# A change to a kernel

A Trainium2 kernel in Tile. Each change is traced through the code before it is run; then its result is given, and at the end why.

## The inputs

From the reference program:

~~~python
kernel_name = 'mk_adj_seq_d2_adj_256_48dfc1'
~~~

The reference program's inputs, by name, type and shape:

~~~text
x: float32 [64, 256, 256]
adj: int32 [64, 256, 256]
L0_gnn_W1: float32 [256, 256]
L0_gnn_a1: float32 [512, 1]
L0_gnn_W2: float32 [256, 256]
L0_gnn_a2: float32 [512, 1]
L0_gnn_w_ff1: float32 [256, 1024]
L0_gnn_b_ff1: float32 [1024]
L0_gnn_w_ff2: float32 [1024, 256]
L0_gnn_b_ff2: float32 [256]
L0_gnn_g_ln1: float32 [256]
L0_gnn_b_ln1: float32 [256]
L0_gnn_g_ln2: float32 [256]
L0_gnn_b_ln2: float32 [256]
L1_gnn_Wq: float32 [256, 256]
L1_gnn_bq: float32 [256]
L1_gnn_Wk: float32 [256, 256]
L1_gnn_bk: float32 [256]
L1_gnn_Wv: float32 [4, 256, 256]
L1_gnn_bv: float32 [4, 256]
L1_gnn_Wo: float32 [256, 256]
L1_gnn_bo: float32 [256]
L1_gnn_W1: float32 [256, 1024]
L1_gnn_b1: float32 [1024]
L1_gnn_W2: float32 [1024, 256]
L1_gnn_b2: float32 [256]
L1_gnn_g1: float32 [256]
L1_gnn_beta1: float32 [256]
L1_gnn_g2: float32 [256]
L1_gnn_beta2: float32 [256]
~~~

## The kernel

This version passes the check below. Parts that the changes do not touch are left out, as marked.

~~~python
import math
from contextlib import ExitStack
import concourse.bass as bass
import concourse.tile as tile
from concourse import mybir
from concourse.masks import make_identity
from concourse._compat import with_exitstack
F32 = mybir.dt.float32
I32 = mybir.dt.int32
AF = mybir.ActivationFunctionType
ALU = mybir.AluOpType
AX = mybir.AxisListType
PSUM = bass.MemoryType.PSUM
P = 128
NEG = -9000000000000000.0
ALPHA = 0.2
# ... lines 17 to 26 left out
):
    nc = tc.nc
    B, N, F = x.shape
    FF = g_wf1.shape[1]
    NR = t_Wv.shape[0]
    H = 8
    DH = F // H
    KB = F // P
    FB = FF // P
    NB = N // P
    G = 2
    T = G * NB
    TN = G * N
    HPB = P // DH
    assert F == 256 and N == 256 and TN == 512 and DH == 32
    const = ctx.enter_context(tc.tile_pool(name="gconst", bufs=1))
    io = ctx.enter_context(tc.tile_pool(name="gio", bufs=2))
    work = ctx.enter_context(tc.tile_pool(name="gwork", bufs=2))
    psum = ctx.enter_context(tc.tile_pool(name="gpsum", bufs=1, space=PSUM))
    ctx.enter_context(nc.allow_non_contiguous_dma(reason="vectors, once"))
    def bank(name):
        return psum.tile([P, 512], F32, tag="g", name=name, bufs=3)
# ... lines 49 to 80 left out
        wt = work.tile([P, KB, F], F32, tag="h1", name=f"{name}wt", bufs=1)
# ... lines 82 to 98 left out
    wf1, wf2 = weight(g_wf1, "wf1"), weight(g_wf2, "wf2")
    bf1 = column(g_bf1, "bf1")
    lg1, lb1 = column(g_g1, "lg1"), column(g_b1, "lb1")
    lg2, lb2 = column(g_g2, "lg2"), column(g_b2, "lb2")
    rg1, rb1, rg2, rb2 = row(g_g1, "rg1"), row(g_b1, "rb1"), row(g_g2, "rg2"), row(g_b2, "rb2")
    rbf2, rbo, rbt2 = row(g_bf2, "rbf2"), row(t_bo, "rbo"), row(t_b2, "rbt2")
    wq, wk, wo = weight(t_Wq, "wq"), weight(t_Wk, "wk"), weight(t_Wo, "wo")
    bq, bk = column(t_bq, "bq"), column(t_bk, "bk")
# ... lines 107 to 111 left out
    b1 = column(t_b1, "b1")
    lg3, lb3 = column(t_g1, "lg3"), column(t_be1, "lb3")
    rg3, rb3, rg4, rb4 = row(t_g1, "rg3"), row(t_be1, "rb3"), row(t_g2, "rg4"), row(t_be2, "rb4")
# ... lines 115 to 117 left out
    def to_features(src, name, scale=None, shift=None):
        dst = work.tile([P, KB, TN], F32, tag="hT", name=name, bufs=3)
        for k in range(KB):
            ps = bank(f"{name}p{k}")
            for t in range(T):
                nc.tensor.transpose(ps[:, t * P:(t + 1) * P], src[:, t, k * P:(k + 1) * P], ident)
            if scale is None:
                nc.vector.tensor_copy(dst[:, k, :], ps)
            else:
                nc.vector.tensor_scalar(dst[:, k, :], ps, scale[:, k:k + 1], shift[:, k:k + 1],
                                        op0=ALU.mult, op1=ALU.add)
        return dst
    def adjacency(u, af):
        aT, off = [], []
# ... lines 132 to 137 left out
            a = work.tile([P, NB * N], F32, tag="aT", name=f"aT{u}_{b}", bufs=4)
# ... lines 139 to 144 left out
    def gat_weighted(u, l, hT, weights, off):
        we, wa = weights
        name = f"{u}_{l}"
        rows = bank(f"rows{name}")
        for k in range(KB):
            nc.tensor.matmul(rows, wa[:, k, :], hT[:, k, :], start=(k == 0), stop=(k == KB - 1))
        wh = work.tile([P, T, F + 1], F32, tag="wh", name=f"wh{name}")
# ... lines 152 to 164 left out
        rz = work.tile([P, T], F32, tag="rz", name=f"rz{name}")
        for b in range(G):
# ... lines 167 to 171 left out
            for t in range(b * NB, (b + 1) * NB):
                nc.scalar.activation(s[:, t, :], s[:, t, :], AF.Exp, bias=nm[:, t:t + 1],
                                     accum_out=z[:, t:t + 1])
# ... lines 175 to 179 left out
    def add_blocks(u, name, y, res, b, lhs, rhs, n):
        ps = bank(f"{name}{u}_{b}")
        for i in range(NB):
            t = b * NB + i
            for k in range(n):
                nc.tensor.matmul(ps[:, i * F:(i + 1) * F], lhs(t, k), rhs(b, k),
                                 start=(k == 0), stop=(k == n - 1))
        bt = slice(b * NB, (b + 1) * NB)
        nc.vector.tensor_tensor(y[:, bt, :].rearrange("p t f -> p (t f)"), ps,
                                res[:, bt, :].rearrange("p t f -> p (t f)"), ALU.add)
    def normed(u, l, y):
        st = work.tile([P, T, 6], F32, tag="st", name=f"st{u}_{l}")
        mv = work.tile([P, T, 2], F32, tag="mv", name=f"mv{u}_{l}")
        ve = work.tile([P, T], F32, tag="ve", name=f"ve{u}_{l}")
        rs = work.tile([P, T], F32, tag="rs", name=f"rs{u}_{l}")
        for t in range(T):
            nc.vector.bn_stats(st[:, t, :], y[:, t, :])
            nc.vector.bn_aggr(mv[:, t, :], st[:, t, :])
        nc.vector.tensor_scalar(ve, mv[:, :, 1], EPS, None, op0=ALU.add)
        nc.gpsimd.tensor_tensor(rs, ve, mhalf, ALU.pow)
        for t in range(T):
            nc.vector.tensor_scalar(y[:, t, :], y[:, t, :], mv[:, t, 0:1], rs[:, t:t + 1],
                                    op0=ALU.subtract, op1=ALU.mult)
        return y
    def affine(u, l, xn, g, b):
        r = work.tile([P, T, F], F32, tag="res", name=f"res{u}_{l}")
        nc.gpsimd.tensor_mul(r, xn, g[:, None, :].to_broadcast([P, T, F]))
        nc.gpsimd.tensor_add(r, r, b[:, None, :].to_broadcast([P, T, F]))
        return r
    def feed_forward(u, l, hT, wi, bi, func, wo_, res):
        h1 = work.tile([P, FB, TN], F32, tag="h1", name=f"h1{u}_{l}", bufs=1)
# ... lines 211 to 221 left out
    def attention(u, hT, aT):
        qk = []
# ... lines 224 to 232 left out
        q, k_ = qk
# ... lines 234 to 245 left out
        def weighted(b, h):
            m, a = divmod(h, HPB)
            hp = slice(a * DH, (a + 1) * DH)
# ... lines 249 to 258 left out
            for i in range(NB):
                nc.scalar.activation(e[:, i, :], ps[:, i, :], AF.Exp, bias=nm[:, 0, i:i + 1],
                                     scale=isd, accum_out=nm[:, 1, i:i + 1])
# ... lines 262 to 264 left out
        def applied(b, h, e, po):
            m, a = divmod(h, HPB)
            hp = slice(a * DH, (a + 1) * DH)
# ... lines 268 to 295 left out
    with tc.For_i(0, B // G, 1) as at:
        u = "g"
        xs, af = load(at)
        aT, off = adjacency(u, af)
        hT = to_features(xs, f"xT{u}")
        att, whs = gat_weighted(u, 0, hT, gat1, off)
        hT = work.tile([P, KB, TN], F32, tag="hT", name=f"gT{u}", bufs=3)
# ... lines 303 to 318 left out
        hT = to_features(xn, f"h1T{u}", lg1, lb1)
# ... lines 320 to 322 left out
        hT = to_features(xn, f"h2T{u}", lg2, lb2)
# ... lines 324 to 330 left out
        hT = to_features(xn, f"h3T{u}", lg3, lb3)
# ... lines 332 to 344 left out
):
    nc = tc.nc
    B, N, F = x.shape
    FF = g_wf1.shape[1]
    H = 8
    DH = F // H
    KB = F // P
    FB = FF // P
    NB = N // P
    G = 2
    T = G * NB
    TN = G * N
    NG = B // G
    HPB = P // DH
    WX = F + 4
    WH = F + 2
    assert F == 256 and N == 256 and TN == 512 and DH == 32
    const = ctx.enter_context(tc.tile_pool(name="const", bufs=1))
    io = ctx.enter_context(tc.tile_pool(name="io", bufs=2))
    work = ctx.enter_context(tc.tile_pool(name="work", bufs=2))
    psum = ctx.enter_context(tc.tile_pool(name="psum", bufs=1, space=PSUM))
    ctx.enter_context(nc.allow_non_contiguous_dma(reason="vectors, once"))
    def bank(name):
        return psum.tile([P, 512], F32, tag="g", name=name, bufs=6)
    Q = P // 32
    def load_x(u):
        xq = io.tile([P, KB, TN], F32, tag="xq", name=f"xq{u}", bufs=1)
        xu = x[G * u:G * (u + 1)].rearrange("b (n r) (k q c) -> q k r (b n) c", r=32, k=KB, c=32)
        for q in range(Q):
            for k in range(KB):
                nc.sync.dma_start(xq[q * 32:(q + 1) * 32, k, :].rearrange("r (n c) -> r n c", c=32), xu[q, k])
        g[u].update(xq=xq)
    def load_rows(u):
        y = io.tile([P, T, F], F32, tag="y", name=f"y{u}", bufs=4)
        nc.sync.dma_start(y, x[G * u:G * (u + 1)].rearrange("b (c p) f -> p (b c) f", p=P))
        g[u].update(y=y)
    def load_adjacency(u):
        aq = io.tile([P, T, N], I32, tag="aq", name=f"aq{u}", bufs=1)
        au = adj[G * u:G * (u + 1)].rearrange("b (n r) (j q c) -> q b r j n c", r=32, j=NB, c=32)
        for q in range(Q):
            for b in range(G):
                nc.sync.dma_start(
                    aq[q * 32:(q + 1) * 32, b * NB:(b + 1) * NB, :].rearrange("r j (n c) -> r j n c", c=32),
                    au[q, b])
        g[u].update(aq=aq)
    def load_first():
        h1 = work.tile([P, FB, TN], F32, tag="h1", name="first", bufs=1)
# ... lines 392 to 405 left out
    lowg = const.tile([P, T], F32, name="lowg")
# ... lines 407 to 414 left out
    def columns(vs, name, queue, tag):
        ns = [v.shape[0] // P for v in vs]
        rows = work.tile([P, KB, TN], F32, tag=tag, name=f"{name}r", bufs=1)[:, 0, 0:P]
        t = const.tile([P, sum(ns)], F32, name=name)
        at, views = 0, []
# ... lines 420 to 423 left out
        ps = bank(f"{name}p")
# ... lines 425 to 433 left out
    def gat_weights():
        w1s = work.tile([P, KB, F], F32, tag="hT", name="gw1")
        nc.scalar.dma_start(w1s, g_W1.rearrange("(c p) f -> p c f", p=P))
        w2e = work.tile([P, KB, WX], F32, tag="wh", name="gw2e")
# ... lines 438 to 466 left out
    wf1, wf2 = weight(g_wf1, "wf1"), weight(g_wf2, "wf2")
    lg1, lb1, bf1, lg2, lb2, bq, bk, lg3, lb3, b1 = columns(
        (g_g1, g_b1, g_bf1, g_g2, g_b2, t_bq, t_bk, t_g1, t_be1, t_b1), "cols", nc.scalar, "q")
    rg1, rb1, rg2, rb2 = row(g_g1, "rg1"), row(g_b1, "rb1"), row(g_g2, "rg2"), row(g_b2, "rb2")
    wq, wk, wo = weight(t_Wq, "wq"), weight(t_Wk, "wk"), weight(t_Wo, "wo")
# ... lines 472 to 478 left out
    rg3, rb3, rg4, rb4 = row(t_g1, "rg3"), row(t_be1, "rb3"), row(t_g2, "rg4"), row(t_be2, "rb4")
    def seven(w, name):
        h = FF // 2
        a11, a12, a21, a22 = (w[:, k, o * h:(o + 1) * h] for o in range(2) for k in range(2))
        s1, s2, s4 = (const.tile([P, h], F32, name=f"{name}s{n}") for n in (1, 2, 4))
        nc.gpsimd.tensor_tensor(s1, a21, a22, ALU.add)
        nc.gpsimd.tensor_tensor(s2, s1, a11, ALU.subtract)
        nc.gpsimd.tensor_tensor(s4, a12, s2, ALU.subtract)
        nc.gpsimd.tensor_tensor(a21, a11, a21, ALU.subtract)
        return a11, a12, a22, s1, s2, a21, s4
    def seven_out(w, name):
        h = F // 2
        b11, b12, b21, b22 = (w[:, k * FB // 2:(k + 1) * FB // 2, o * h:(o + 1) * h]
                              for k in range(2) for o in range(2))
        t1, t2, t4 = (const.tile([P, FB // 2, h], F32, name=f"{name}t{n}") for n in (1, 2, 4))
        nc.gpsimd.tensor_tensor(t1, b12, b11, ALU.subtract)
        nc.gpsimd.tensor_tensor(t2, b22, t1, ALU.subtract)
        nc.gpsimd.tensor_tensor(t4, b21, t2, ALU.subtract)
        nc.gpsimd.tensor_tensor(b12, b22, b12, ALU.subtract)
        return b11, b21, b22, t1, t2, b12, t4
    def shifted(w, blocks, shift, bias, name):
        ps = bank(f"{name}sp{blocks[0]}")
        for f in blocks:
            for k in range(KB):
                nc.tensor.matmul(ps[:, f:f + 1], w[:, k, f * P:(f + 1) * P], shift[:, k:k + 1],
                                 start=(k == 0), stop=(k == KB - 1))
        fs = slice(blocks[0], blocks[-1] + 1)
        nc.vector.tensor_tensor(bias[:, fs], bias[:, fs], ps[:, fs], ALU.add)
# ... lines 507 to 519 stand in the diff
            scaled(w, lg2)
        yield
        ps = bank("rbvp")
        for k in range(KB):
            nc.tensor.matmul(ps, lb2[:, k:k + 1].to_broadcast([P, P]), wv[:, k].rearrange("p r f -> p (r f)"),
                             start=(k == 0), stop=(k == KB - 1))
        nc.vector.tensor_tensor(rbv, rbv, ps, ALU.add)
        scaled(wv.rearrange("p c r f -> p c (r f)"), lg2)
        shifted(w1, range(FB // 2), lb3, b1, "b1")
        yield
        shifted(w1, range(FB // 2, FB), lb3, b1, "b1")
        scaled(w1, lg3)
        w1s.extend(seven(w1, "w1"))
        w2s.extend(seven_out(w2, "w2"))
        yield
    fold = folding()
    rows = work.tile([P, T, 2 * F], F32, tag="v", name="rows", bufs=1)
    for n, (rb, v) in enumerate(((rb1, g_bf2), (rb2, t_bo), (rb3, t_b2))):
        nc.gpsimd.tensor_add(rb, rb, row(v, None, rows[:, n, :F]))
    mark = {}
    def behind(*names):
        stack = ExitStack()
        for n in names:
            stack.enter_context(tc.issue_after(mark[n].ins))
        return stack
    def to_features(src, name):
        dst = work.tile([P, KB, TN], F32, tag="hT", name=name)
        for k in range(KB):
            ps = bank(f"{name}p{k}")
            for t in range(T):
                nc.tensor.transpose(ps[:, t * P:(t + 1) * P], src[:, t, k * P:(k + 1) * P], ident)
            (nc.vector.tensor_copy if k else nc.scalar.copy)(dst[:, k, :], ps)
        return [dst[:, k] for k in range(KB)]
    def adjacency(u, aq):
        aT = work.tile([P, T, N], I32, tag="aT", name=f"aT{u}")
        nc.vector.transpose(aT.rearrange("p t n -> p (t n)"), aq.rearrange("p t n -> p (t n)"))
        return aT
    def normed_features(u, l, xn, natural=False, queues=(nc.sync,)):
        yt = work.tile([P, Q, KB, T, 32], F32, tag="yt", name=f"yt{u}_{l}", bufs=1)
# ... lines 559 to 563 left out
            hT = work.tile([P, KB, TN], F32, tag="hT", name=f"hT{u}_{l}")
# ... lines 565 to 570 left out
        hT = work.tile([P, Q, KB, T, 32], F32, tag="hT", name=f"hT{u}_{l}")
# ... lines 572 to 581 left out
    def early_first(z):
        d = g[z]
        d["aT"] = work.tile([P, T, N], I32, tag="aT", name=f"aT{z}")
        for b in range(G):
# ... lines 586 to 590 left out
            nc.scalar.copy(d["aT"][:, b * NB:(b + 1) * NB, :].rearrange("p t n -> p (t n)"), ps)
        d["xT"] = to_features(d["y"], f"xT{z}")
    def checked(u, aq):
        a = aq.rearrange("p t n -> p (t n)")
        nc.vector.scalar_tensor_tensor(a, a, 1.0, a, op0=ALU.subtract, op1=ALU.mult,
                                       accum_out=other[:, u:u + 1])
    def projected(u, hT, blocks, xp):
        if xp is None:
            xp = work.tile([P, T, WX], F32, tag="wh", name=f"xp{u}")
        for t in blocks:
            ps = bank(f"xpp{u}_{t}")
# ... lines 602 to 604 left out
            nc.scalar.copy(xp[:, t, :], ps[:, :WX])
        return xp
    def score_rows(u, l, wh, c):
        rows = bank(f"rows{u}_{l}")
        for t in range(T):
# ... lines 610 to 637 stand in the diff
        for t in blocks:
            b, i = divmod(t, NB)
            ps = bank(f"hpp{u}_{t}")
            for j in range(NB):
                nc.tensor.matmul(ps[:, :WH], s[:, b * NB + j, i * P:(i + 1) * P],
                                 xp[:, b * NB + j, :WH], start=(j == 0), stop=(j == NB - 1))
            nc.scalar.copy(hp[:, t, :WH], ps[:, :WH])
        return hp
    def add_blocks(u, name, y, b, lhs, rhs, n):
        ps = bank(f"{name}{u}_{b}")
        for i in range(NB):
            t = b * NB + i
            for k in range(n):
                nc.tensor.matmul(ps[:, i * F:(i + 1) * F], lhs(t, k), rhs(b, k),
                                 start=(k == 0), stop=(k == n - 1))
        yb = y[:, b * NB:(b + 1) * NB, :].rearrange("p t f -> p (t f)")
        mark["summed"] = nc.vector.tensor_tensor(yb, ps, yb, ALU.add)
    def normed(u, l, y, blocks=range(T)):
        applied_norm(y, *norm(u, l, y, blocks))
# ... lines 657 to 663 stand in the diff
        for t in blocks:
            nc.vector.bn_stats(st[:, t, :], y[:, t, :])
            nc.vector.bn_aggr(mv[:, t, :], st[:, t, :])
        nc.gpsimd.tensor_scalar(rs[:, bt], mv[:, bt, 1], EPS, 0.0, op0=ALU.add, op1=ALU.add)
        nc.gpsimd.tensor_tensor(rs[:, bt], rs[:, bt], mhalf[:, bt], ALU.pow)
        if l == 3:
            nc.gpsimd.tensor_add(high[:, bt], high[:, bt], mv[:, bt, 0])
        return blocks, mv, rs, nm
    def applied_norm(y, blocks, mv, rs, nm):
        bt = slice(blocks[0], blocks[0] + len(blocks))
        nc.vector.scalar_tensor_tensor(nm[:, bt], mv[:, bt, 0], -1.0, rs[:, bt],
                                       op0=ALU.mult, op1=ALU.mult)
        for t in blocks:
            mark["normed"] = nc.scalar.activation(y[:, t, :], y[:, t, :], AF.Identity,
                                                  bias=nm[:, t:t + 1], scale=rs[:, t:t + 1])
# ... lines 679 to 685 stand in the diff
            return tt[:, n * N:(n + 1) * N].rearrange("p (t a r) -> p t a r", t=NB, r=32)
        def sub(n, x_, y_):
            nc.vector.tensor_tensor(moving(n), x_, y_, ALU.subtract)
        sub(0, quarter[0][1], quarter[0][0])
        sub(1, quarter[1][1], moving(0))
        sub(2, quarter[1][1], quarter[0][1])
        sub(3, quarter[1][0], moving(1))
        halves = range(2)
# ... lines 694 to 700 stand in the diff
                nc.tensor.matmul(ps[:, i * N:(i + 1) * N], w_[:, f * P:(f + 1) * P], m,
                                 start=first and i == 0, stop=True,
                                 skip_group_check=True)
        def pair(ps):
            return ps.rearrange("p (f n) -> p f n", f=2)
        def copied(h, o, b, ps):
            mark["copied"] = nc.scalar.copy(out(h, o, b), pair(ps))
        def added(h, o, b):
            mark["added"] = nc.vector.tensor_tensor(out(h, o, b), pair(one[h]), out(h, o, b), ALU.add)
# ... lines 710 to 716 stand in the diff
            n, h = name[0], "ab".index(name[1])
            if n == "2":
                two[h] = bank(f"h1b{u}_{l}_{h}")
                product(two[h], h, a12, quarter[1][0], True)
                copied(h, 0, 0, two[h])
            elif n == "1":
                one[h] = bank(f"h1a{u}_{l}_{h}")
                product(one[h], h, a11, quarter[0][0], True)
                added(h, 0, 0)
            elif n == "5":
                product(two[h], h, s1, moving(0), True)
                copied(h, 1, 1, two[h])
                mark["fifth"] = mark["copied"]
            elif n == "3":
                product(two[h], h, s4, quarter[1][1], False)
                copied(h, 0, 1, two[h])
            elif n == "6":
                product(one[h], h, s2, moving(1), False)
# ... lines 735 to 741 stand in the diff
            elif n == "s":
                done(h, 1, 1)
            else:
                product(one[h], h, a22, moving(3), False)
                done(h, 1, 0, one[h])
        def steps(names):
# ... lines 748 to 822 stand in the diff
        wvf = wv.rearrange("p c r f -> p c (r f)")
        for t in blocks:
            ps = bank(f"vp{u}_{t}")
            for k in range(KB):
                nc.tensor.matmul(ps, hT[k][:, t * P:(t + 1) * P], wvf[:, k, :],
                                 start=(k == 0), stop=(k == KB - 1))
            nc.vector.tensor_tensor(v[:, t, :], ps, rbv, ALU.add)
        return v
    isd = 1.0 / math.sqrt(DH)
    def weighted(u, b, m, q, k_, aT):
        n = f"{u}_{b}_{m}"
        ps = [bank(f"sp{n}_{a}") for a in range(HPB)]
        for j in range(NB):
            j0 = b * N + j * P
            for a in range(HPB):
                hp = slice(a * DH, (a + 1) * DH)
                nc.tensor.matmul(ps[a][:, j * N:(j + 1) * N], k_[hp, m, j0:j0 + P],
                                 q[hp, m, b * N:(b + 1) * N], start=True, stop=True)
        e = work.tile([P, HPB, NB * N], F32, tag="e", name=f"e{n}")
        ea = work.tile([P, HPB, NB * N], F32, tag="ea", name=f"ea{n}")
        ab = aT[:, b * NB:(b + 1) * NB, :].rearrange("p t n -> p (t n)")
        for a in range(HPB):
            mark[f"exp{b * KB + m}"] = nc.scalar.activation(e[:, a, :], ps[a], AF.Exp, scale=isd)
        return b, m, ab, e, ea
    def masked(b, m, ab, e, ea, pairs=(0, 2)):
        for a in pairs:
            nc.vector.tensor_tensor(ea[:, a:a + 2, :], e[:, a:a + 2, :],
                                    ab[:, None, :].to_broadcast([P, 2, NB * N]), ALU.mult)
    def node_sums(b, m, ab, e, ea):
        es = work.tile([P, HPB, N], F32, tag="es", name=f"es_{b}_{m}")
        mark[f"summed{b * KB + m}"] = nc.vector.tensor_add(es, e[:, :, 0:N], e[:, :, N:2 * N])
        return e, ea, es
    def applied(b, m, v, e, ea, es, po, zo):
        terms = [(j, v[:, b * NB + j, r * F + m * P:r * F + (m + 1) * P], w)
                 for r, w in ((0, e), (1, ea)) for j in range(NB)]
        for n, (j, vs, w) in enumerate(terms):
            for a in range(HPB):
                hp = slice(a * DH, (a + 1) * DH)
                nc.tensor.matmul(po[hp, m * N:(m + 1) * N], vs[:, hp], w[:, a, j * N:(j + 1) * N],
                                 start=(n == 0), stop=(n == len(terms) - 1))
        for a in range(HPB):
# ... lines 864 to 870 stand in the diff
        nc.gpsimd.tensor_add(low, low, rq)
        nc.vector.transpose(rz.rearrange("p (n r) -> p n r", r=32),
                            rq[:, :, None].to_broadcast([P, KB * N // 32, 32]))
        mark[f"divided{b}"] = nc.vector.tensor_tensor(
            oT[:, :, b * N:(b + 1) * N], po.rearrange("p (m n) -> p m n", m=KB),
            rz.rearrange("p (m n) -> p m n", m=KB), ALU.mult)
    def early(z):
        d = g[z]
        xT = work.tile([P, KB, TN], F32, tag="hT", name=f"xT{z}")
        nc.vector.transpose(xT.rearrange("p k n -> p (k n)"), d["xq"].rearrange("p k n -> p (k n)"))
        d["xT"] = [xT[:, k] for k in range(KB)]
    def early_adjacency(z):
        g[z]["aT"] = adjacency(z, g[z]["aq"])
# ... lines 884 to 931 stand in the diff
        affine(y[:, bt, :], rg4, rb4)
        b = slice(G * u + bt.start // NB, G * u + bt.stop // NB)
        nc.sync.dma_start(out[b].rearrange("b (c p) f -> p (b c) f", p=P), y[:, bt, :])
    def finish(u, y, b):
        normed(u, 3, y, range(b * NB, (b + 1) * NB))
        stored(u, y, slice(b * NB, (b + 1) * NB))
    def first_hidden(x_):
        X = g[x_]
        hT = X["hT"]
        if x_ == 0:
# ... lines 942 to 957 stand in the diff
        def scores(n):
            e[n] = weighted(y_, *quads[n], q, k_, Y["aT"])
        def masks(n, *pairs):
            masked(*e[n], *pairs)
        def totals(n):
            e[n] = node_sums(*e[n])
        def sums(n):
            b, m = quads[n]
            if m == 0:
                acc[b] = [psum.tile([P, 512], F32, tag=t_, name=f"{t_}{y_}_{b}") for t_ in ("po", "zo")]
# ... lines 968 to 974 stand in the diff
        def first(names, ends=0):
            if X:
                steps(names)
# ... lines 978 to 988 stand in the diff
            steps = first_hidden(x_) if X else None
            scores(1)
            if Z:
                early(z)
            masks(1)
            totals(1)
            piece()
            sums(0)
            first("2a 1a 5a", 1)
            scores(2)
            sums(1)
            shares(0)
            first("3a 6a", 1)
            masks(2, (0,))
            first("2b 1b")
            masks(2, (2,))
            first("5b 7a 3b ra 6b")
            totals(2)
            first("4a 7b")
            scores(3)
# ... lines 1009 to 1109 stand in the diff
        affine(g[0]["y"], rg1, rb1)
        load_x(2)
# ... lines 1112 to 1120 stand in the diff
        for u in range(NG):
            turn(u, u + 1, u + 2)
    c = work.tile([P, 4], F32, tag="mv", name="checks")
    for n, v in enumerate((low, lowg, high, other)):
        nc.vector.tensor_reduce(c[:, n:n + 1], v, AX.X, ALU.add)
    s = work.tile([P, 1], F32, tag="ve", name="checked")
    nc.vector.tensor_reduce(s, c[:, 0:3], AX.X, ALU.add)
# ... lines 1128 to 1130 left out
    nc.vector.tensor_tensor(good[:, 0:1], good[:, 0:1], good[:, 1:2], ALU.mult)
    ps = bank("goodp")
    nc.tensor.matmul(ps[:1, :1], good[:, 0:1], ones[:, 0:1], start=True, stop=True)
    nc.vector.tensor_scalar(bad, ps[:1, :1], -1.0, float(P), op0=ALU.mult, op1=ALU.add)
# ... lines 1135 to 1150 left out
def kernel(**inputs):
# ... lines 1152 to 1156 left out
    for name in _INS:
        a = _np.ascontiguousarray(inputs[name])
        arrays[f"in_{name}_dram"] = a
        args.append(nc.dram_tensor(f"in_{name}_dram", a.shape, mybir.dt.from_np(a.dtype), kind="ExternalInput").ap())
    shape = inputs["x"].shape
    args.append(nc.dram_tensor("out_0_dram", shape, F32, kind="ExternalOutput").ap())
# ... lines 1163 to 1166 left out
~~~

## The check

Each version is built for the chip and then run in the instruction-level simulator with its race detector on. The run must end, and the outputs must be finite and agree with the reference within bounds. A version can fail by a data race, a semaphore race, a deadlock, NaN or inf, wrong values, a read of memory that it has not written, or a refusal by the build. The simulator fills memory that was never written with NaN and refuses most reads of bytes that still belong to an earlier tile. Tile gives a tile its slot at its first write; tiles of one tag take their slots in the order in which the code first writes them, while other ready work may be reordered; a deadlock over slots is found when the kernel is built.

## Change 1, to the kernel above

~~~diff
--- before.py
+++ after.py
@@ -507,13 +507,14 @@
     def scaled(w, scale):
         for k in range(KB):
             nc.gpsimd.tensor_scalar(w[:, k], w[:, k], scale[:, k:k + 1], 1.0, op0=ALU.mult, op1=ALU.mult)
-    wf1s, w1s, w2s = [], [], []
+    wf1s, wf2s, w1s, w2s = [], [], [], []
     def folding():
         shifted(wf1, range(FB // 2), lb1, bf1, "bf1")
         yield
         shifted(wf1, range(FB // 2, FB), lb1, bf1, "bf1")
         scaled(wf1, lg1)
         wf1s.extend(seven(wf1, "wf1"))
+        wf2s.extend(seven_out(wf2, "wf2"))
         yield
         for w, bias, name in ((wq, bq, "bq"), (wk, bk, "bk")):
             shifted(w, range(KB), lb2, bias, name)
@@ -610,28 +611,37 @@
             nc.tensor.transpose(rows[:, t * P:(t + 1) * P],
                                 wh[:, t, c:c + 1].to_broadcast([P, P]), ident)
         return rows
-    def gat_softmax(u, l, wh, rows, c, aT):
-        name = f"{u}_{l}"
-        s = (work.tile([P, T, N], F32, tag="s", name=f"s{name}", bufs=1) if u > 1 else
-             work.tile([P, 2 * T, N], F32, tag="e", name=f"s{name}")[:, :T])
-        z = work.tile([P, T], F32, tag="z", name=f"z{name}")
-        for b in range(G):
+    class Softmax:
+        def __init__(s, u, l, wh, rows, c):
+            s.u, s.wh, s.rows, s.c = u, wh, rows, c
+            s.s = (work.tile([P, T, N], F32, tag="s", name=f"s{u}_{l}", bufs=1) if u > 1 else
+                   work.tile([P, 2 * T, N], F32, tag="e", name=f"s{u}_{l}")[:, :T])
+            s.z = work.tile([P, T], F32, tag="z", name=f"z{u}_{l}")
+        def block(s, b):
+            return s.s[:, b * NB:(b + 1) * NB, :].rearrange("p t n -> p (t n)")
+        def scores(s, b):
             for t in range(b * NB, (b + 1) * NB):
-                nc.scalar.activation(s[:, t, :], rows[:, b * N:(b + 1) * N], AF.Identity,
-                                     bias=wh[:, t, c:c + 1])
-            sb = s[:, b * NB:(b + 1) * NB, :].rearrange("p t n -> p (t n)")
-            nc.vector.scalar_tensor_tensor(sb, sb, ALPHA, sb, op0=ALU.mult, op1=ALU.max)
-            nc.scalar.activation(sb, sb, AF.Exp)
+                nc.scalar.activation(s.s[:, t, :], s.rows[:, b * N:(b + 1) * N], AF.Identity,
+                                     bias=s.wh[:, t, s.c:s.c + 1])
+            nc.vector.scalar_tensor_tensor(s.block(b), s.block(b), ALPHA, s.block(b), op0=ALU.mult, op1=ALU.max)
+        def exp(s, b):
+            nc.scalar.activation(s.block(b), s.block(b), AF.Exp)
+        def masks(s, b):
             for t in range(b * NB, (b + 1) * NB):
-                nc.vector.scalar_tensor_tensor(s[:, t, :], s[:, t, :], 1.0, aT[:, t, :],
-                                               op0=ALU.mult, op1=ALU.mult,
-                                               accum_out=z[:, t:t + 1])
-        nc.vector.reciprocal(z, z)
-        nc.gpsimd.tensor_add(lowg, lowg, z)
-        return s, z
-    def scaled_rows(wh, z, w):
-        for t in range(T):
-            mark["scaled"] = nc.scalar.activation(wh[:, t, :w], wh[:, t, :w], AF.Copy, scale=z[:, t:t + 1])
+                nc.vector.scalar_tensor_tensor(s.s[:, t, :], s.s[:, t, :], 1.0, g[s.u]["aT"][:, t, :],
+                                               op0=ALU.mult, op1=ALU.mult, accum_out=s.z[:, t:t + 1])
+        def shares(s):
+            nc.vector.reciprocal(s.z, s.z)
+            nc.gpsimd.tensor_add(lowg, lowg, s.z)
+        def all(s):
+            for b in range(G):
+                s.scores(b)
+                s.exp(b)
+                s.masks(b)
+            s.shares()
+        def scaled(s, w):
+            for t in range(T):
+                nc.scalar.activation(s.wh[:, t, :w], s.wh[:, t, :w], AF.Copy, scale=s.z[:, t:t + 1])
     def gat_first(u, s, xp, hp=None, blocks=range(T)):
         if hp is None:
             hp = work.tile([P, T, WX], F32, tag="wh", name=f"hp{u}")
@@ -657,7 +667,7 @@
     def norm(u, l, y, blocks=range(T)):
         n, t0 = f"{u}_{l}_{blocks[0]}", blocks[0]
         bt = slice(t0, t0 + len(blocks))
-        st = work.tile([P, T, 6], F32, tag="st", name=f"st{n}")
+        st = work.tile([P, T, 6], F32, tag="st", name=f"st{n}", bufs=1)
         mv = work.tile([P, T, 2], F32, tag="mv", name=f"mv{n}")
         rs = work.tile([P, T], F32, tag="rs", name=f"rs{n}")
         nm = work.tile([P, T], F32, tag="nm", name=f"nm{n}")
@@ -679,7 +689,7 @@
     def affine(y, g_, b_):
         nc.vector.tensor_mul(y, y, g_[:, None, :].to_broadcast(list(y.shape)))
         nc.vector.tensor_add(y, y, b_[:, None, :].to_broadcast(list(y.shape)))
-    def hidden_seven(u, l, hT, w, bi, func, h1, tt):
+    def hidden_seven(u, l, hT, w, bi, func, d, tt):
         a11, a12, a22, s1, s2, s3, s4 = w
         quarter = [[hT[k][:, b * NB:(b + 1) * NB] for b in range(G)] for k in range(KB)]
         def moving(n):
@@ -694,7 +704,7 @@
         one, two = ([None, None] for _ in halves)
         def out(h, o, b):
             f = o * FB // 2 + 2 * h
-            return h1[:, f:f + 2, b * N:(b + 1) * N]
+            return d["h1"][:, f:f + 2, b * N:(b + 1) * N]
         def product(ps, h, w_, m, first):
             for i in range(2):
                 f = 2 * h + i
@@ -710,7 +720,7 @@
         def done(h, o, b, ps=None):
             for i in range(2):
                 f = o * FB // 2 + 2 * h + i
-                y = h1[:, f, b * N:(b + 1) * N]
+                y = d["h1"][:, f, b * N:(b + 1) * N]
                 nc.scalar.activation(y, y if ps is None else ps[:, i * N:(i + 1) * N], func,
                                      bias=bi[:, f:f + 1])
         def step(name):
@@ -735,7 +745,7 @@
                 added(h, 0, 1)
             elif n == "r":
                 for f in range(2 * h, 2 * h + 2):
-                    nc.scalar.activation(h1[:, f, :], h1[:, f, :], func, bias=bi[:, f:f + 1])
+                    nc.scalar.activation(d["h1"][:, f, :], d["h1"][:, f, :], func, bias=bi[:, f:f + 1])
             elif n == "7":
                 product(one[h], h, s3, moving(2), False)
                 added(h, 1, 1)
@@ -748,75 +758,55 @@
             for name in names.split():
                 step(name)
         return steps
-    def hidden_out_block(u, l, y, h1, wo_, t):
-        b, i = divmod(t, NB)
-        if i == 0:
-            hidden_ps[u, l] = bank(f"yfp{l}_{u}_{b}")
-        ps = hidden_ps[u, l]
-        for k in range(FB):
-            nc.tensor.matmul(ps[:, i * F:(i + 1) * F], h1[:, k, t * P:(t + 1) * P], wo_[:, k, :],
-                             start=(k == 0), stop=(k == FB - 1))
-        if i == NB - 1:
-            yb = y[:, b * NB:(b + 1) * NB, :].rearrange("p t f -> p (t f)")
-            nc.vector.tensor_tensor(yb, ps, yb, ALU.add)
-    def hidden_out_seven(u, l, y, h1, w, s1, s2, s3, s4):
-        b11, b21, b22, t1, t2, t3, t4 = w
-        K2, F2 = FB // 2, F // 2
-        a11, a12, a21, a22 = (h1[:, k * K2:(k + 1) * K2, b * N:(b + 1) * N]
-                              for b in range(2) for k in range(2))
-        nc.vector.tensor_tensor(s1, a21, a22, ALU.add)
-        nc.vector.tensor_tensor(s2, s1, a11, ALU.subtract)
-        nc.vector.tensor_tensor(s4, a12, s2, ALU.subtract)
-        mark["quarters"] = nc.vector.tensor_tensor(s3, a11, a21, ALU.subtract)
-        def product(ps, a, w_, first):
+    class HiddenOut:
+        def __init__(s, u, l, y, h1, w, sums):
+            K2 = FB // 2
+            s.n, s.y, s.w, s.s = f"{l}_{u}", y, w, sums
+            s.a = [h1[:, k * K2:(k + 1) * K2, b * N:(b + 1) * N] for b in range(2) for k in range(2)]
+            s.ps = {}
+        def sums(s, *which):
+            a11, a12, a21, a22 = s.a
+            s1, s2, s3, s4 = s.s
+            for n in which:
+                o, x_, y_, op = ((s1, a21, a22, ALU.add), (s2, s1, a11, ALU.subtract),
+                                 (s3, a11, a21, ALU.subtract), (s4, a12, s2, ALU.subtract))[n - 1]
+                mark["quarters"] = nc.vector.tensor_tensor(o, x_, y_, op)
+        def product(s, n):
+            b11, b21, b22, t1, t2, t3, t4 = s.w
+            K2, F2 = FB // 2, F // 2
+            if n in (1, 2, 5):
+                s.ps[n] = bank(f"yf{n}_{s.n}")
+            for old, new in ((1, 6), (6, 7), (7, 4), (5, 3)):
+                if n == new:
+                    s.ps[n] = s.ps[old]
+            a, w_ = {1: (s.a[0], b11), 2: (s.a[1], b21), 5: (s.s[0], t1), 6: (s.s[1], t2),
+                     3: (s.s[3], b22), 7: (s.s[2], t3), 4: (s.a[3], t4)}[n]
             for i in range(NB):
                 for k in range(K2):
-                    nc.tensor.matmul(ps[:, i * F2:(i + 1) * F2], a[:, k, i * P:(i + 1) * P], w_[:, k, :],
-                                     start=first and i == 0 and k == 0, stop=True, skip_group_check=True)
-        def added(b, o, ps):
-            yq = y[:, b * NB:(b + 1) * NB, o * F2:(o + 1) * F2]
-            nc.vector.tensor_tensor(yq, ps[:, :F].rearrange("p (i f) -> p i f", i=NB), yq, ALU.add)
-        n = f"{l}_{u}"
-        one = bank(f"yf1{n}")
-        product(one, a11, b11, True)
-        added(0, 0, one)
-        yield
-        two = bank(f"yf3{n}")
-        product(two, s1, t1, True)
-        added(1, 1, two)
-        yield
-        ps = bank(f"yf2{n}")
-        product(ps, a12, b21, True)
-        added(0, 0, ps)
-        yield
-        product(one, s2, t2, False)
-        added(0, 1, one)
-        yield
-        product(two, s4, b22, False)
-        added(0, 1, two)
-        yield
-        product(one, s3, t3, False)
-        added(1, 1, one)
-        yield
-        product(one, a22, t4, False)
-        added(1, 0, one)
-        yield
-    hidden_ps = {}
-    def hidden_out(u, l, y, h1, wo_):
-        for t in range(T):
-            hidden_out_block(u, l, y, h1, wo_, t)
-    def queries_keys(u, hT):
-        qk = []
-        for w, c, name in ((wq, bq, "q"), (wk, bk, "k")):
-            d = work.tile([P, KB, TN], F32, tag=name, name=f"{name}{u}", bufs=1)
-            for m in range(KB):
-                ps = bank(f"{name}p{u}_{m}")
-                for k in range(KB):
-                    nc.tensor.matmul(ps, w[:, k, m * P:(m + 1) * P], hT[k],
-                                     start=(k == 0), stop=(k == KB - 1))
-                nc.scalar.activation(d[:, m, :], ps, AF.Identity, bias=c[:, m:m + 1])
-            qk.append(d)
-        return qk
+                    nc.tensor.matmul(s.ps[n][:, i * F2:(i + 1) * F2], a[:, k, i * P:(i + 1) * P], w_[:, k, :],
+                                     start=n in (1, 2, 5) and i == 0 and k == 0, stop=True,
+                                     skip_group_check=True)
+        def add(s, n):
+            b, o = {1: (0, 0), 2: (0, 0), 5: (1, 1), 6: (0, 1), 3: (0, 1), 7: (1, 1), 4: (1, 0)}[n]
+            F2 = F // 2
+            yq = s.y[:, b * NB:(b + 1) * NB, o * F2:(o + 1) * F2]
+            nc.vector.tensor_tensor(yq, s.ps[n][:, :F].rearrange("p (i f) -> p i f", i=NB), yq, ALU.add)
+        def __call__(s, *which):
+            for n in which:
+                s.product(n)
+                s.add(n)
+    def out_sums(u, l):
+        return [work.tile([P, HPB, NB * N], F32, tag=t, name=f"{t}q{u}_{l}")[:, :, i * N:(i + 1) * N]
+                for t in ("e", "ea") for i in range(2)]
+    def projection(u, hT, name, w, c):
+        d = work.tile([P, KB, TN], F32, tag=name, name=f"{name}{u}", bufs=1)
+        def step(m):
+            ps = bank(f"{name}p{u}_{m}")
+            for k in range(KB):
+                nc.tensor.matmul(ps, w[:, k, m * P:(m + 1) * P], hT[k],
+                                 start=(k == 0), stop=(k == KB - 1))
+            nc.scalar.activation(d[:, m, :], ps, AF.Identity, bias=c[:, m:m + 1])
+        return d, step
     def values(u, hT, blocks, v=None):
         if v is None:
             v = work.tile([P, T, 2 * F], F32, tag="v", name=f"v{u}", bufs=1)
@@ -864,7 +854,7 @@
             nc.tensor.matmul(zo[a * DH:(a + 1) * DH, m * N:(m + 1) * N], ones, es[:, a, :],
                              start=True, stop=True)
     def divided(u, b, po, zo, oT):
-        rz = work.tile([P, KB * N], F32, tag="rz", name=f"rz{u}_{b}", bufs=1)
+        rz = work.tile([P, KB * N], F32, tag="s" if u < NG - 1 else "yt", name=f"rz{u}_{b}", bufs=1)
         rq = work.tile([P, KB * N // 32], F32, tag="rq", name=f"rq{u}_{b}")
         nc.vector.transpose(rz, zo)
         nc.vector.reciprocal(rq, rz.rearrange("p (n r) -> p n r", r=32)[:, :, 0])
@@ -884,48 +874,42 @@
     def project(z, blocks=range(T)):
         d = g[z]
         d["xp"] = projected(z, d["xT"], blocks, d.get("xp"))
-    def first_rows(z):
-        g[z]["rows"] = score_rows(z, 0, g[z]["xp"], F + 2)
+    def first_scores(z):
+        d = g[z]
+        d["m"] = Softmax(z, 0, d["xp"], score_rows(z, 0, d["xp"], F + 2), F + 3)
+    def second_scores(z):
+        d = g[z]
+        d["m"] = Softmax(z, 1, d["hp"], score_rows(z, 1, d["hp"], F), F + 1)
     def first_softmax(z):
+        first_scores(z)
+        g[z]["m"].all()
+        g[z]["m"].scaled(WH)
+    def second_softmax(z):
+        second_scores(z)
+        g[z]["m"].all()
+        g[z]["m"].scaled(F)
+    def first_sums(z, blocks=range(T)):
         d = g[z]
-        d["s"], d["z"] = gat_softmax(z, 0, d["xp"], d["rows"], F + 3, d["aT"])
-    def first_scaled(z):
-        scaled_rows(g[z]["xp"], g[z]["z"], WH)
-    def first_scores(z):
-        first_rows(z)
-        first_softmax(z)
-        first_scaled(z)
-    def second_rows(z):
-        g[z]["rows"] = score_rows(z, 1, g[z]["hp"], F)
-    def second_softmax(z):
+        d["hp"] = gat_first(z, d["m"].s, d["xp"], None if blocks[0] == 0 else d["hp"], blocks)
+    def second_sums(z):
         d = g[z]
-        d["s"], d["z"] = gat_softmax(z, 1, d["hp"], d["rows"], F + 1, d["aT"])
-        scaled_rows(d["hp"], d["z"], F)
-    def second_scores(z):
-        second_rows(z)
-        second_softmax(z)
-    def second_sums(x_, on_tensor=False):
-        d = g[x_]
-        s, hp, y = d["s"], d["hp"], d["y"]
         for b in range(G):
-            add_blocks(x_, "ygp", y, b,
-                       lambda t, k: s[:, t // NB * NB + k, t % NB * P:(t % NB + 1) * P],
-                       lambda b, k: hp[:, b * NB + k, :F], NB)
-        normed(x_, 0, y)
-        if on_tensor:
-            next(fold)
-        d["hT"] = to_features(y, f"h1T{x_}") if on_tensor else normed_features(x_, 0, y)
+            add_blocks(z, "ygp", d["y"], b,
+                       lambda t, k: d["m"].s[:, t // NB * NB + k, t % NB * P:(t % NB + 1) * P],
+                       lambda b, k: d["hp"][:, b * NB + k, :F], NB)
     left = []
-    def out_pieces(u, y, h1, last):
+    def out_pieces(u, y, h1):
         if u == NG - 2:
             s = [work.tile([P, T, N], F32, tag="s", name=f"sq{u}", bufs=1),
                  work.tile([P, T, WX], F32, tag="wh", name=f"wq{u}")[:, :, :N]]
             s += [io.tile([P, T, N], F32, tag=t, name=f"sq{u}_{t}", bufs=1) for t in ("xq", "aq")]
         else:
-            s = [work.tile([P, HPB, NB * N], F32, tag=t, name=f"{t}q{u}")[:, :, i * N:(i + 1) * N]
-                 for t in ("e", "ea") for i in range(2)]
-        for n, _ in enumerate(hidden_out_seven(u, 1, y, h1, w2s, *s)):
-            if last and n in (4, 6):
+            s = out_sums(u, 1)
+        end = HiddenOut(u, 1, y, h1, w2s, s)
+        end.sums(1, 2, 4, 3)
+        for n, p in enumerate((1, 5, 2, 6, 3, 7, 4)):
+            end(p)
+            if n in (4, 6):
                 finish(u, y, n // 6)
             yield
     def stored(u, y, bt):
@@ -942,16 +926,17 @@
             hT = [h.rearrange("p (t a r) -> p t a r", t=T, r=32) for h in hT]
         X["h1"] = work.tile([P, FB, TN], F32, tag="h1", name=f"h1{x_}_0", bufs=1)
         tt = work.tile([P, Q, KB, T, 32], F32, tag="yt", name=f"tt{x_}_0", bufs=1)
-        return hidden_seven(x_, 0, hT, wf1s, bf1, AF.Relu, X["h1"],
+        return hidden_seven(x_, 0, hT, wf1s, bf1, AF.Relu, X,
                             tt.rearrange("p q k t r -> p (q k t r)"))
     def piece():
         if left:
             next(left[0], None)
     def turn(y_, x_, z):
         Y, X, Z = (g.get(u) for u in (y_, x_, z))
-        hT = Y["hT"]
-        q, k_ = queries_keys(y_, hT)
+        hT, y = Y["hT"], Y["y"]
         quads = [(b, m) for b in range(G) for m in range(KB)]
+        q, query = projection(y_, hT, "q", wq, bq)
+        k_, key = projection(y_, hT, "k", wk, bk)
         oT = q
         acc = [None] * G
         e = {}
@@ -968,7 +953,6 @@
             applied(b, m, v, *e.pop(n), *acc[b])
         def shares(b):
             divided(y_, b, *acc[b], oT)
-        y = Y["y"]
         def out_(b):
             add_blocks(y_, "yop", y, b, lambda t, k: oT[:, k, t * P:(t + 1) * P],
                        lambda b, k: wo[:, k, :], KB)
@@ -978,11 +962,21 @@
             else:
                 for _ in range(ends):
                     piece()
-        scores(0)
-        if z + 1 < NG:
-            load_x(z + 1)
-        with tc.manual_schedule(engines={getattr(mybir.EngineType, n) for n in
-                                         ("PE", "SP", "DVE", "Activation")[:4 if X else 2]}):
+        order = tc.manual_schedule(engines={getattr(mybir.EngineType, n) for n in
+                                            ("PE", "SP", "DVE", "Activation")[:3]})
+        with order:
+            query(0)
+            query(1)
+            if X:
+                applied_norm(X["y"], *X.pop("n"))
+            key(0)
+            key(1)
+            if X:
+                X["hT"] = normed_features(x_, 0, X["y"])
+                affine(X["y"], rg1, rb1)
+            scores(0)
+            if z + 1 < NG:
+                load_x(z + 1)
             masks(0)
             totals(0)
             v = values(y_, hT, range(T))
@@ -1009,101 +1003,146 @@
             first("sa rb sb", 2)
             masks(3)
             totals(3)
-            sums(2)
-            last = norm(waiting[0][0], 3, waiting[0][1]) if waiting else None
             if Z:
                 project(z, range(0, T // 2))
             first("4b")
+            sums(2)
             sums(3)
+            last = norm(waiting[0][0], 3, waiting[0][1]) if waiting else None
             shares(1)
             out_(0)
             piece()
             if Z:
                 project(z, range(T // 2, T))
+            if X:
+                out = HiddenOut(x_, 0, X["y"], X["h1"], wf2s, out_sums(x_, 0))
+                out.sums(1, 2)
             out_(1)
             if Z:
-                first_rows(z)
+                first_scores(z)
             if waiting:
                 applied_norm(waiting[0][1], *last)
-            normed(y_, 2, y)
+            n = norm(y_, 2, y)
+            if X:
+                out.product(1)
+                out.sums(4, 3)
+            applied_norm(y, *n)
             if Z:
                 early_adjacency(z)
-        if X:
-            hT = normed_features(y_, 2, y, queues=(nc.sync, nc.scalar))
-        if Z:
-            with behind("transposed", "placed"):
-                first_softmax(z)
-        if X:
-            affine(X["y"], rg1, rb1)
-        else:
-            piece()
-            hT = to_features(y, f"h3T{y_}")
-            hT = [h.rearrange("p (t a r) -> p t a r", t=T, r=32) for h in hT]
-        affine(y, rg3, rb3)
-        if X:
-            hidden_out(x_, 0, X["y"], X["h1"], wf2)
-        h1 = work.tile([P, FB, TN], F32, tag="h1", name=f"h1{y_}_1", bufs=1)
-        tt = work.tile([P, HPB, NB * N], F32, tag="e", name=f"tt{y_}_1")
-        second = hidden_seven(y_, 1, hT, w1s, b1, AF.Gelu, h1, tt.rearrange("p a n -> p (a n)"))
-        second("2a 1a 2b 1b 5a 5b")
-        if Z:
-            with behind("copied"):
-                first_scaled(z)
-        second("3a 3b 6a ra 6b rb")
-        if Z:
-            Z["hp"] = gat_first(z, Z["s"], Z["xp"], None, range(0, T // 2))
-        second("7a sa 7b sb")
-        if Z:
-            gat_first(z, Z["s"], Z["xp"], Z["hp"], range(T // 2, T))
-        second("4a 4b")
-        if X:
-            with behind("fifth"):
-                normed(x_, 1, X["y"])
-            X["hT"] = (normed_features(x_, 1, X["y"], natural=True) if Z
-                       else to_features(X["y"], f"h2T{x_}"))
-        if Z:
+            if X:
+                out.product(2)
+                hT = normed_features(y_, 2, y, queues=(nc.sync, nc.scalar))
+                out.add(1)
+                out.add(2)
+            else:
+                piece()
+                hT = to_features(y, f"h3T{y_}")
+                hT = [h.rearrange("p (t a r) -> p t a r", t=T, r=32) for h in hT]
+                affine(y, rg3, rb3)
+            if X:
+                out(5)
+            if Z:
+                Z["m"].scores(0)
+            if X:
+                out(6)
+            if Z:
+                Z["m"].scores(1)
+                Z["m"].exp(0)
+                Z["m"].exp(1)
+            if X:
+                out(3)
+            tt = work.tile([P, HPB, NB * N], F32, tag="e", name=f"tt{y_}_1")
+            second = hidden_seven(y_, 1, hT, w1s, b1, AF.Gelu, Y, tt.rearrange("p a n -> p (a n)"))
+            if X:
+                out(7)
+            if Z:
+                Z["m"].masks(0)
+            if X:
+                out(4)
+            h1 = Y["h1"] = work.tile([P, FB, TN], F32, tag="h1", name=f"h1{y_}_1", bufs=1)
+            second("2a 1a")
+            if Z:
+                Z["m"].masks(1)
+                Z["m"].shares()
+            second("2b 1b")
+            if X:
+                n = norm(x_, 1, X["y"])
+            second("5a 5b")
+            if Z:
+                Z["m"].scaled(WH)
+            second("3a 3b 6a 6b")
+            if waiting:
+                stored(*waiting.pop(), slice(0, T))
+            if z + 1 < NG:
+                load_rows(z + 1)
+            if X:
+                applied_norm(X["y"], *n)
+            if Z:
+                first_sums(z, range(0, T // 2))
+            second("ra rb 7a 7b")
+            if Z:
+                X["hT"] = normed_features(x_, 1, X["y"], natural=True)
+                first_sums(z, range(T // 2, T))
+            if X:
+                affine(y, rg3, rb3)
+            second("sa sb 4a 4b")
+            if X and not Z:
+                X["hT"] = to_features(X["y"], f"h2T{x_}")
+            if y_ >= NG - 2:
+                pieces = out_pieces(y_, y, h1)
+                if X:
+                    left.append(pieces)
+                    affine(X["y"], rg2, rb2)
+                else:
+                    for _ in pieces:
+                        pass
+                return
+            second_scores(z)
+            out = HiddenOut(y_, 1, y, h1, w2s, out_sums(y_, 1))
+            out.product(1)
+            out.sums(1, 2)
+            Z["m"].scores(0)
+            out.add(1)
+            out.product(2)
+            Z["m"].scores(1)
+            Z["m"].exp(0)
+            Z["m"].exp(1)
+            out.sums(4, 3)
+            out.add(2)
+            out(5)
+            Z["m"].masks(0)
+            out(6)
+            Z["m"].masks(1)
+            Z["m"].shares()
+            Z["m"].scaled(F)
+            out(3)
+            affine(X["y"], rg2, rb2)
+            out(7)
             checked(z, Z["aq"])
-        if z + 1 < NG:
-            load_adjacency(z + 1)
-        if waiting:
-            with behind("added"):
-                stored(*waiting.pop(), slice(0, T))
-        if z + 1 < NG:
-            load_rows(z + 1)
-        if Z:
-            second_rows(z)
-        pieces = out_pieces(y_, y, h1, y_ >= NG - 2)
-        if y_ == NG - 2:
-            left.append(pieces)
-            affine(X["y"], rg2, rb2)
-            return
-        for n, _ in enumerate(pieces):
-            if Z and n == 2:
-                second_softmax(z)
-            if Z and n == 5:
-                second_sums(z)
-        if not X:
-            return
-        with behind("summed", "quarters"):
-            affine(X["y"], rg2, rb2)
-        waiting.append((y_, y))
+            if z + 1 < NG:
+                load_adjacency(z + 1)
+            second_sums(z)
+            Z["n"] = norm(z, 0, Z["y"])
+            out(4)
+            waiting.append((y_, y))
     waiting = []
-    def first_sums(z):
-        g[z]["hp"] = gat_first(z, g[z]["s"], g[z]["xp"])
     with tc.manual_schedule(engines={mybir.EngineType.PE, mybir.EngineType.SP}):
-        for stage in (early_first, project, first_scores):
+        for stage in (early_first, project, first_softmax):
             stage(0)
         early_first(1)
         next(fold)
-        for stage in (project, first_scores):
+        for stage in (project, first_softmax):
             stage(1)
         first_sums(0)
         next(fold)
-        second_scores(0)
+        second_softmax(0)
         first_sums(1)
         next(fold)
-        second_scores(1)
-        second_sums(0, on_tensor=True)
+        second_softmax(1)
+        second_sums(0)
+        normed(0, 0, g[0]["y"])
+        next(fold)
+        g[0]["hT"] = to_features(g[0]["y"], "h1T0")
         with behind("summed"):
             for u in range(2):
                 checked(u, g[u]["aq"])
@@ -1112,9 +1151,12 @@
         load_rows(2)
         load_adjacency(2)
         first_hidden(0)("2a 1a 2b 1b 5a 5b 3a 3b 6a ra 6b rb 7a sa 7b sb 4a 4b")
-        hidden_out(0, 0, g[0]["y"], g[0]["h1"], wf2)
+        first = HiddenOut(0, 0, g[0]["y"], g[0]["h1"], wf2s, out_sums(0, 0))
+        first.sums(1, 2, 4, 3)
+        first(1, 2, 5, 6, 3, 7, 4)
         normed(0, 1, g[0]["y"])
         second_sums(1)
+        g[1]["n"] = norm(1, 0, g[1]["y"])
         g[0]["hT"] = to_features(g[0]["y"], "h2T0")
         affine(g[0]["y"], rg2, rb2)
         next(fold)
~~~

### Trace

1. The hunks in order.
- 507: `wf2s`, and `seven_out(wf2, "wf2")` in the fold; three new const tiles, `wf2` changed in place.
- 610: `gat_softmax` becomes class `Softmax`; tags "s" (u > 1) or "e" (u ≤ 1), and "z".
- 657: tag "st" drops to bufs=1.
- 679 to 735: `hidden_seven` takes a dict and reads `d["h1"]` late.
- 748: `HiddenOut` replaces `hidden_out` and `hidden_out_seven`; `out_sums` takes tags "e" and "ea"; `projection` replaces `queries_keys`.
- 864: `rz` moves to tag "s" or "yt".
- 884: stage helpers are split and `out_pieces` is reordered.
- 942 to 1009: `turn` is reordered under one manual schedule of PE, SP and DVE.
- 1112: the prelude uses `HiddenOut` for graph 0's first feed-forward, and norms are carried in `g[..]["n"]`.

2. `seven_out(wf2, ...)`. The blocks imply FB = 8. Each of t1, t2, t4 is [128, 4, 128] F32, 2048 B per partition, 6144 B together. The "rz" tag frees 2048 B and "st" 96 B, so growth is about 4000 B. Is there room? Several const tiles are in left-out lines, so the total cannot be formed. This stays open. The in-place change of b12 is safe: `hidden_out`, the only printed reader of plain `wf2`, is gone. `wf2s` is filled by the second `next(fold)`, before the prelude builds `HiddenOut`.

3. `HiddenOut` arithmetic. Old `one`: a11·b11, then +s2·t2, +s3·t3, +a22·t4. The new chain is 1, 6, 7, 4 through `((1, 6), (6, 7), (7, 4), (5, 3))`, with `s.s[1], t2`, `s.s[2], t3` and `s.a[3], t4`. Old `two`: s1·t1, then +s4·b22; new 5, then 3 with `s.s[3], b22`. The destinations in `add` match: 1 and 2 to (0,0), 6 and 3 to (0,1), 5 and 7 to (1,1), 4 to (1,0). Is the sum order usable? `sums(1, 2, 4, 3)` writes s1, then s2 from s1, then s4 from s2, then s3. Values agree.

4. Accumulation flags. Start is set only for n in (1, 2, 5) at i = 0, k = 0. The Trainium skill's PSUM page says this clears the written bits of the whole bank for the quadrants touched, so the i = 1 columns are overwritten at k = 0 and added to for k = 1 to 3. Products 6, 7, 4 and 3 start nothing and add. Each add precedes the next product into its bank: `out.add(1)` comes before `out(6)` in both halves of the turn. Closed.

5. Late `d["h1"]`. `hidden_seven(y_, 1, ..., Y, ...)` issues only the `sub` writes into `tt` when called. `Y["h1"]` is bound after `out(4)`, the last reader of `X["h1"]`, and before `second("2a 1a")`. Tag "h1" has one slot, and its holder is done in code order. Closed by that placement.

6. The carried norm. `g[1]["n"] = norm(1, 0, ...)` in the prelude is popped in turn 0 by `X.pop("n")`; `Z["n"]` feeds the next turn. Between them at most two "mv"/"rs" tiles are live. "st" is released after `bn_aggr`, so one slot suffices.

7. `rz` on tag "s" in a turn. The previous `Softmax` tile there is last read by `second_sums(z)` in the turn before, and the new one is written by `Z["m"].scores(0)` after `shares(1)`. In the last turn "s" is held by `out_pieces` of NG-2, and `rz` uses "yt". Pieces there: 1 + 1 + 1 + 2 + 1 + 1 = 7 `next` calls for 7 yields, all before the last `h1`. `finish` at n = 4 follows product 3 (batch 0 complete) and at n = 6 follows product 4. Closed.

8. Tag "e" inside a turn. `out_sums` is a comprehension with `work.tile(...)` inside `for t in ("e", "ea") for i in range(2)`. It makes four tiles, two of tag "e" (for s1 and s2) and two of tag "ea" (for s3 and s4), not one tile cut in half. The pool has bufs=2. In `turn`, `out.sums(1, 2)` follows `sums(2)` and `sums(3)`, which release both score tiles. `tt` of tag "e" follows `out(5)` and `out(3)`, so s1 is finished. The Softmax there has z ≥ 2 and uses "s". Two slots suffice in the turn.

9. Tag "e" in the prelude. Here u is 0 or 1, so `work.tile([P, 2 * T, N], F32, tag="e", ...)` is taken by every Softmax. By hand, with slots A and B:
- `first_softmax(0)` takes A, `first_softmax(1)` takes B.
- `first_sums(0)` ends A; `second_softmax(0)` takes A.
- `first_sums(1)` ends B; `second_softmax(1)` takes B.
- `second_sums(0)` ends A.
B now holds `g[1]["m"].s`, whose last readers are the matmuls of `second_sums(1)`.

10. Who comes before `second_sums(1)`? The code reads:
`first = HiddenOut(0, 0, ..., out_sums(0, 0))`
`first.sums(1, 2, 4, 3)`
`first(1, 2, 5, 6, 3, 7, 4)`
`normed(0, 1, g[0]["y"])`
`second_sums(1)`.
s1's tile takes A at its first write. s2 is computed as `(s2, s1, a11, ALU.subtract)` into a second "e" tile, which needs a slot while s1 is being read. A belongs to s1 and B to `g[1]["m"].s`, so no slot is left.

11. Can B become free another way? Its release needs the `add_blocks` matmuls of `second_sums(1)`, on PE. The block is `tc.manual_schedule(engines={mybir.EngineType.PE, mybir.EngineType.SP})`, so PE keeps code order. Products 1, 2 and 5 can go: they need h1, h1 and s1. Product 6 reads `s.s[1]`, which is s2 and has no slot. The matmuls of `second_sums(1)` stand behind it on PE. DVE is free to reorder here, but no DVE instruction releases B. Can A serve s2? It is released only after s1's last reader, and the s2 subtraction itself reads s1. Thus s2 waits for B, B waits for `second_sums(1)`, that waits behind product 6 on PE, and product 6 waits for s2. The cycle closes.

12. Did the removed code need this? The old prelude called `hidden_out(0, 0, ...)`, which read h1 and `wf2` directly and took no "e" tile. B could therefore stay held until `second_sums(1)`. The new `out_sums(0, 0)` is what adds the demand.

13. The remaining "ea" demand: two tiles in the prelude with nothing else of that tag live. The banks taken at the end of a turn are rows, yf1, yf2, yf5 and the two of `second_sums(z)`, six of six. `hT` in a turn holds Y's and X's tiles until `values`, then `early(z)` takes Y's slot. Nothing there fails.

14. Weighing. The space total of step 2 is only a possibility and rests on left-out lines. The cycle of steps 9 to 11 rests on printed lines: bufs=2, two "e" tiles made by the comprehension, one held by graph 1's softmax, and PE order fixed. It holds on every schedule. Forecast: the scheduler finds a deadlock over the "e" slots in the prelude while building.

Verdict before the run: it deadlocks (chance of passing: 4 in 100).

### Result

The version deadlocked.

~~~text
DeadlockException: Deadlock detected!
Tile eq0_0_622 (needed by I-626, InstTensorTensor from kernel.py::773) is waiting for a slot of tag 'e' of pool 'work' (bufs=2); all of that tag's slots are held by eq0_0_621, s1_1_455.
If the tiles on a line above must be live at the same time, raise bufs= for their tag or give some of them another tag.
  line 1205, in kernel: with tile.TileContext(nc) as tc:
~~~

## Trying a fix

Steps 8 to 11 found this. `eq0_0_621` is s1's tile and `eq0_0_622` is s2's, whose first write I-626 waits; `s1_1_455` is graph 1's softmax tile, held for `second_sums(1)`. A repair must let s1 and s2 share one "e" tile, since each fills only half.

~~~diff
--- before.py
+++ after.py
@@ -797,6 +797,6 @@
                 s.add(n)
     def out_sums(u, l):
-        return [work.tile([P, HPB, NB * N], F32, tag=t, name=f"{t}q{u}_{l}")[:, :, i * N:(i + 1) * N]
-                for t in ("e", "ea") for i in range(2)]
+        pair = [work.tile([P, HPB, NB * N], F32, tag=t, name=f"{t}q{u}_{l}") for t in ("e", "ea")]
+        return [w[:, :, i * N:(i + 1) * N] for w in pair for i in range(2)]
     def projection(u, hT, name, w, c):
         d = work.tile([P, KB, TN], F32, tag=name, name=f"{name}{u}", bufs=1)
~~~

One "e" tile now carries s1 and s2 in disjoint column halves, so the prelude needs one slot beside `s1_1` and product 6 no longer waits behind itself. Every caller writes a sum before the product that reads it, and the list order is unchanged. Pool sizes stay as they were. The risk left is a later slot or order fault in `turn` that the deadlock hid. Chance of passing: 77 in 100.

The patched version passed the check.

The run confirms that the patch cures the fault for the check: one "e" slot beside `s1_1` is enough in the prelude, and neither space nor the order in `turn` stopped this build. The patched version was not run on a chip. It adds no engine order but gives up separate slots, so s1's half is released only together with s2's. The prelude's call, both calls in `turn` and the one in `out_pieces` go through the mended helper. Sharing a tile is one repair, not one that must be made: the message itself names a larger `bufs=` or another tag, though whether those fit in the space left cannot be told from the printed lines.

## Why change 1 failed

The rule comes from the message together with the printed prelude order: a first write cannot get a slot while every slot of its tag is held, and, where no other slot of the tag can come free, a fixed engine order must not put the last reader of a holder behind an instruction that waits for that slot, directly or, as product 6 does on PE, for data that the waiting write makes.

Before the change, the four-tile comprehension stood in `out_pieces`, which ran at the end of a turn with both "e" slots free. The prelude used `hidden_out`, which takes no "e" tile.

On a chip. The build stops while the instructions are being ordered, so no program exists and nothing reaches a chip.

The trace in hindsight. The forecast was right, and steps 8 to 11 decided it. One detail of step 1 is false: `out_pieces` is rewritten around `HiddenOut` but not reordered, since the removed generator already ran its products in the order 1, 5, 2, 6, 3, 7, 4 and its sums in the order s1, s2, s4, s3. Nothing later rests on it. Recounted: 6144 − 2048 − 96 = 4000 B in step 2, and 1 + 1 + 1 + 2 + 1 + 1 = 7 `next` calls in step 7. Step 2 left space open because of left-out lines. The patched version keeps `seven_out(wf2, "wf2")` and builds, which settles that doubt. It also keeps the schedule of PE, SP and DVE in `turn` and passes, so the `turn` findings of steps 5 to 8 and 13 hid no second failure; only the tile counts of steps 8 and 13 no longer apply to it, since each call now makes one "e" tile and one "ea" tile.

To carry over. When a helper that allocates tiles, in a comprehension for instance, is called from a new place, count the tiles per tag it really makes and add those still live there. Then check whether the fixed engine order puts the holder's last reader behind an instruction that waits for a slot, or behind one that needs what the waiting instruction writes.
